# A change to a kernel

A Trainium2 kernel in raw Bass. Each change is traced through the code before it is run; then its result is given, and at the end why.

## The inputs

From the reference program:

~~~python
kernel_name = 'mk_conv_preact_d4_conv_nhwc128_r4_915453'
~~~

The reference program's inputs, by name, type and shape:

~~~text
x: float32 [16, 28, 28, 32]
L0_conv_w_qkv: float32 [32, 96]
L0_conv_b_qkv: float32 [96]
L0_conv_w_proj: float32 [32, 32]
L0_conv_b_proj: float32 [32]
L1_conv_w1: float32 [4, 8, 8]
L1_conv_dw: float32 [3, 3, 1, 32]
L1_conv_in_proj_w: float32 [64, 32]
L1_conv_conv1d_w: float32 [32, 3]
L1_conv_conv1d_b: float32 [32]
L1_conv_x_proj_w: float32 [24, 32]
L1_conv_dt_proj_w: float32 [32, 8]
L1_conv_dt_proj_b: float32 [32]
L1_conv_A_log: float32 [32, 8]
L1_conv_D_param: float32 [32]
L1_conv_out_proj_w: float32 [32, 32]
L1_conv_gamma: float32 [32]
L1_conv_beta: float32 [32]
L1_conv_w2: float32 [4, 8, 8]
L1_conv_wout: float32 [4, 8, 8]
L2_conv_Wa1: float32 [32, 16]
L2_conv_ba1: float32 [16]
L2_conv_Wa2: float32 [32, 16]
L2_conv_ba2: float32 [16]
L2_conv_Wb1: float32 [32, 16]
L2_conv_bb1: float32 [16]
L2_conv_Wb2: float32 [32, 16]
L2_conv_bb2: float32 [16]
L2_conv_ln2_g: float32 [16]
L2_conv_ln2_b: float32 [16]
L2_conv_Wg: float32 [32, 32]
L2_conv_bg: float32 [32]
L2_conv_Wz: float32 [16, 32]
L2_conv_bz: float32 [32]
L3_conv_Wix: float32 [32, 32]
L3_conv_Wim: float32 [32, 32]
L3_conv_Wfx: float32 [32, 32]
L3_conv_Wfm: float32 [32, 32]
L3_conv_Wcx: float32 [32, 32]
L3_conv_Wcm: float32 [32, 32]
L3_conv_Wox: float32 [32, 32]
L3_conv_Wom: float32 [32, 32]
L3_conv_bi: float32 [1, 32]
L3_conv_bf: float32 [1, 32]
L3_conv_bc: float32 [1, 32]
L3_conv_bo: float32 [1, 32]
~~~

## The kernel

This version passes the check below. Parts that the changes do not touch are left out, as marked.

~~~python
import numpy as np
import concourse.bass as bass
from concourse import mybir
from contextlib import ExitStack
F32 = mybir.dt.float32
BF16 = mybir.dt.bfloat16
ALU = mybir.AluOpType
ACT = mybir.ActivationFunctionType
AX = mybir.AxisListType
P = 128
B, H, W, C = 16, 28, 28, 32
G = P // C
J = B // G
T = H * W
N = J * T
SP = 7
LP = T // SP
WS = 7
WT = WS * WS
WP = 64
NH, HD = 4, 8
NW = W // WS
ST = WS * W
NS = N // ST
R, DS = 8, 8
C2 = 16
HT = T // 2
EPS = 1e-5
SCALE = HD ** -0.5
(U_Q, U_K, U_V, U_P, U_A, U_B, U_G, U_X, U_M) = (0, 1, 2, 3, 4, 5, 6, 7, 11)
(U_Z, U_X2, U_WO, U_OUT, U_U, U_CV, U_DL, NU) = (15, 16, 17, 18, 19, 22, 31, 32)
def build(nc, a, out):
    ctx = ExitStack()
    with ctx:
        def sb(name, shape, stack=ctx, dtype=F32):
            return stack.enter_context(nc.sbuf_tensor(name, shape, dtype))
        def sem(name):
            return ctx.enter_context(nc.semaphore(name))
        X = sb("X", [P, N])
        XN = sb("XN", [P, J * 30 * 30])
        BD = sb("BD", [P, NU, P])
        WBC = sb("WBC", [P, 2, 3 * C])
        sel = sb("sel", [3 * C, DS, P], ctx, BF16)
        ident = sb("ident", [P, P])
        bd = sb("bd", [P, G])
        m16 = sb("m16", [P, 16])
        mask8 = sb("mask8", [P, NH])
        m8 = sb("m8", [P, 8])
        maskz = sb("maskz", [P, G])
        WZ = sb("WZ", [P, 2, P])
        VB = sb("VB", [P, P])
        BL = sb("BL", [3, G, C])
        half3 = sb("half3", [3, 1])
        BAB = sb("BAB", [P, 2, C])
        epsc = sb("epsc", [P, 1])
        vec = sb("vec", [P, 16])
        (V_BQ, V_BK, V_BV, V_BP, V_CB, V_DTB, V_D, V_GA, V_BE, V_BG, V_BZ, V_LG, V_BQS, V_BZF, V_BO) = range(15)
        lnb = sb("lnb", [C2, 1])
        Aneg = sb("Aneg", [P, DS])
        W4 = sb("W4", [P, NU, C])
        wzraw = sb("wzraw", [P, C])
        wzs = sb("wzs", [P, C])
# ... lines 63 to 66 left out
        pairs = [ctx.enter_context(nc.psum_tensor(f"pair{i}", [P, 2, 512], F32)) for i in range(4)]
        banks = [pairs[i // 2][:, i % 2, :] for i in range(8)]
        TRB = 5
        setup = ExitStack()
        NB = sb("NB", [P, 18, C], setup)
        TB = sb("TB", [P, 18, C], setup)
        W8 = sb("W8", [P, 3, 8], setup)
        W8X = sb("W8X", [P, C], setup)
        DW = sb("DW", [P, 9], setup)
        C1 = sb("C1", [P, 3], setup)
        AL = sb("AL", [P, DS], setup)
        AE = sb("AE", [P, DS], setup)
        WIN = sb("WIN", [P, 1, C], setup)
# ... lines 80 to 82 left out
        XT = sb("XT", [P, J, G, SP, C], raw)
        XS = sb("XS", [P, J, SP, G, C], raw)
# ... lines 85 to 93 left out
        PT = sb("PT", [P, 2, 2, 2, P], att)
        AO = sb("AO", [P, 2, ST], att)
# ... lines 96 to 101 left out
        NA = 4
        S1 = sb("S1", [P, T + 2], ssm)
        DL = sb("DL", [P, 2, T], ssm)
# ... lines 105 to 108 left out
        NHC = 4
# ... lines 110 to 112 left out
        US = sb("US", [P, J, T], ssm)
        ZS = sb("ZS", [P, J, T], ssm)
        X2 = sb("X2", [P, J, T], ssm)
        YA = sb("YA", [P, 2, T], ssm)
        DU = sb("DU", [P, T], ssm)
# ... lines 118 to 126 left out
        XR = sb("XR", [P, 2, H, J, 32], tri)
# ... lines 128 to 133 left out
        ZT = sb("ZT", [P, 14 * P], tri)
        Gt = sb("Gt", [P, J, T], tri)
        Y = sb("Y", [P, J, T], tri)
# ... lines 137 to 139 left out
        gates = sb("gates", [P, 2, 5, 112], rec)
        hst = sb("hst", [P, 2, 112], rec)
        prods = sb("prods", [P, 2, 112], rec)
# ... lines 143 to 156 left out
        s_hf = sem("s_hf")
# ... lines 158 to 162 left out
        s_xn = sem("s_xn")
        def sems(names):
            return [sem(n) for n in names.split()]
        qk_d, v_r, s_r, t_r, av_r, pj_r, q_r, k_r, exp_r, ring_r = sems("qk_d v_r s_r t_r av_r pj_r q_r k_r exp_r ring_r")
        xw_r, km_r, pn_r, max_r, sub_r, sum_r, rec_r, ao_r, x1_r = sems("xw_r km_r pn_r max_r sub_r sum_r rec_r ao_r x1_r")
        PRODUCTS = "conv x2 u z delta xB xC out var wout".split()
        p_ = {n: sem("p_" + n) for n in PRODUCTS + ["B", "C"]}
        c_ = {n: sem("c_" + n) for n in PRODUCTS}
        a_e, a_u, a_l, a_w, a_da, a_rs = sems("a_e a_u a_l a_w a_da a_rs")
        v_b, v_s, v_c, v_cc, v_dl, v_du, v_y1, v_y2, v_nt1 = sems("v_b v_s v_c v_cc v_dl v_du v_y1 v_y2 v_nt1")
        g_ya, g_ml, g_cw, g_mid, g_low, g_nt0, g_nt2, s1z = sems("g_ya g_ml g_cw g_mid g_low g_nt0 g_nt2 s1z")
        t_pr, t_g, t_z, t_t, t_o, t_sg, t_gd, t_za, t_q, t_r1, t_r2 = sems("t_pr t_g t_z t_t t_o t_sg t_gd t_za t_q t_r1 t_r2")
        t_te, t_xr, t_p1, t_zc, t_c, t_v, t_n, t_y, t_x3, t_pp, t_zz = sems("t_te t_xr t_p1 t_zc t_c t_v t_n t_y t_x3 t_pp t_zz")
        r_z, r_zo, r_t, r_x, r_g, r_go, r_th = sems("r_z r_zo r_t r_x r_g r_go r_th")
        r_in, r_1, r_c, r_h, r_te, r_o = sems("r_in r_1 r_c r_h r_te r_o")
        s_out = [sem("s_out0"), sem("s_out1")]
        block = ctx.enter_context(nc.Block())
        def strip(s):
            return bass.ds(s * ST, ST)
        def windows(ap):
            return ap.rearrange("p (r w c) -> p w r c", r=WS, w=NW)
        def bcast(ap, axis, n):
            ap = ap.unsqueeze(axis)
            shape = list(ap.shape)
            shape[axis] = n
            return ap.broadcast_to(shape)
        def flat(buf):
            return buf[:, :, :].rearrange("p b t -> p (b t)")
        def evac_in(eng, q):
            n, stop = 4 * q, 4 * q + 4
            while n < stop:
                j, s = divmod(n, SP)
                m = min(stop - n, SP - s)
                src = banks[q][:, LP * (n % 4):LP * (n % 4 + m)].rearrange("p (s t) -> p s t", s=m)
                dst = X[:, T * j:T * j + T].rearrange("p (t s) -> p s t", s=SP)[:, s:s + m]
                ins = (eng.activation(dst, src, ACT.Copy) if eng is nc.scalar else eng.tensor_copy(dst, src))
                n += m
            ins.then_inc(s_ev, 1)
        def halves(ap):
            return ap.rearrange("p (h t) -> p h t", h=2)
        PAIR = dict(B=0, C=1, conv=2, u=2, delta=2, xC=2, xB=3, wout=3, out=3, var=3, z=3, x2=3)
        def result(name):
            return pairs[PAIR[name]][:, :, 0:HT]
        FACTORS = (0, 1, 4, 5)
        LAST = (6, 7, 2, 3)
        def take_z(eng, g, columns):
            first = 4 - 4 * (g % 2)
            for b in columns:
                dst = Zc[32 * b:32 * b + H, :, C2 * g:C2 * g + C2].rearrange("p j c -> p c j")
                src = banks[first + b][32 * b:32 * b + H, 0:448].rearrange("p (c j) -> p c j", c=C2)
                ins = eng.activation(dst, src, ACT.Copy) if eng is nc.scalar else eng.tensor_copy(dst, src)
            return ins
        def parts(i):
            return [b if 0 <= b < J else None for b in (i + 2, i + 1, i, i - 1, i - 2)]
        def upper(ap):
            return ap.bitcast(BF16).rearrange("p (t two) -> p t two", two=2)[:, :, 1]
        SSM_STEPS = range(-2, J + 2)
        def rep(dram, off, rows, cols, stride):
            return bass.AP(dram.tensor, off, [[0, G], [stride, rows], [1, cols]])
        loads = {}
        def load(eng, dst, src, stage=1):
            s = s_wp if eng is nc.gpsimd else s_w[stage]
            eng.dma_start(dst, src).then_inc(s, 16)
            loads[s.name] = loads.get(s.name, 0) + 1
        def col(eng, k, name, off=0, stage=1):
            load(eng, vec[:, k:k + 1], bass.AP(a[name].tensor, off, [[0, G], [1, C], [1, 1]]), stage)
        def loaded(eng, stage):
            for s in (s_w[stage], s_wp)[0:2 - min(stage, 1)]:
                eng.wait_ge(s, 16 * loads[s.name])
        @block.sync
        def _(eng):
# ... lines 234 to 257 left out
            def w4(u, name, cols=C, stride=C, c0=0):
                load(eng, W4[:, u, c0:c0 + cols], rep(a[name], 0, C, cols, stride), 2)
# ... lines 260 to 263 left out
            for k, m in enumerate("oifc"):
                w4(U_X + k, f"L3_conv_W{m}x")
                w4(U_M + k, f"L3_conv_W{m}m")
            load(eng, wzraw[:, :], bass.AP(a["L2_conv_Wz"].tensor, 0, [[0, 8], [C, C2], [1, C]]), 2)
            with nc.allow_non_contiguous_dma(reason="small per-channel vectors"):
                col(eng, V_BG, "L2_conv_bg", stage=2)
                col(eng, V_BO, "L3_conv_bo", stage=2)
                load(eng, vec[:, V_LG:V_LG + 1], bass.AP(a["L2_conv_ln2_g"].tensor, 0, [[0, 8], [1, C2], [1, 1]]), 2)
            for k, m in enumerate(("ba1", "ba2", "bb1", "bb2")):
                load(eng, BAB[:, k // 2, C2 * (k % 2):C2 * (k % 2) + C2], bass.AP(a["L2_conv_" + m].tensor, 0, [[0, P], [1, C2]]), 2)
            for k, m in enumerate("ifc"):
                load(eng, BL[k:k + 1, :, :], bass.AP(a["L3_conv_b" + m].tensor, 0, [[0, 1], [0, G], [1, C]]), 2)
            ov = out.rearrange("b h w c -> (b h w c)").rearrange("(r p c) -> p r c", p=112, c=C)
            def store(t, par):
                eng.wait_ge(r_o, t + 1)
                eng.dma_start(ov[:, bass.ds(t * 4, 4), :], Os[:, par]).then_inc(s_out[par], 16)
            with eng.Fori(0, H // 2) as it:
                store(it * 2, 0)
                store(it * 2 + 1, 1)
            for p_ in range(2):
                eng.wait_ge(s_out[p_], 16 * (H // 2))
        @block.gpsimd
        def _(eng):
            eng.memset(NB[:, 16:18, :], 0.0).then_inc(s_z0, 1)
            eng.memset(ident[:, :], 0.0).then_inc(s_mk, 1)
            for m in (bd, m16, m8):
                eng.memset(m[:, :], 1.0).then_inc(s_mk, 1)
            eng.wait_ge(s_mk, 4)
            eng.affine_select(out=ident[:, :], in_=ident[:, :], compare_op=ALU.not_equal, fill=1.0,
                              base=0, pattern=[[-1, P]], channel_multiplier=1).then_inc(s_mk, 1)
            for m, w, n in ((bd, 32, G), (m16, 8, 16), (m8, 16, 8)):
                eng.affine_select(out=m[:, :], in_=m[:, :], compare_op=ALU.is_ge, fill=0.0,
                                  base=0, pattern=[[-w, n]], channel_multiplier=1).then_inc(s_mk, 1)
            eng.memset(half3[:, :], 0.5).then_inc(s_hf, 1)
            eng.wait_ge(s_hf, 1)
            eng.affine_select(out=half3[:, :], in_=half3[:, :], compare_op=ALU.not_equal, fill=1.0,
                              base=-2, pattern=[[0, 1]], channel_multiplier=1).then_inc(s_hf, 1)
            eng.wait_ge(s_mk, 8)
            for m, w, n in ((bd, 32, G), (m16, 8, 16), (m8, 16, 8)):
                eng.affine_select(out=m[:, :], in_=m[:, :], compare_op=ALU.is_ge, fill=0.0,
                                  base=w - 1, pattern=[[w, n]], channel_multiplier=-1).then_inc(s_mk, 1)
            with nc.allow_non_contiguous_dma(reason="small per-channel vectors"):
                for k in range(3):
                    col(eng, V_BQ + k, "L0_conv_b_qkv", C * k, stage=0)
                col(eng, V_BP, "L0_conv_b_proj", stage=0)
            eng.wait_ge(s_ev, 8)
# ... lines 310 to 312 left out
            def pool_att(s, par):
# ... lines 314 to 330 left out
                if cur:
                    for g in range(G):
                        eng.wait_ge(rec_r, 4 * s + g + 1)
                        pg = Pr[:, par, g, :, 0:WT]
                        eng.tensor_tensor(pg, pg, bcast(rc[:, g, :], 2, WT), ALU.mult).then_inc(pn_r, 1)
            for s in (-1, 0, 1, 2):
                pool_att(s, s % 2)
# ... lines 338 to 345 left out
            def pool_ssm(i):
                f, k, c, m, w = parts(i)
                def add(n):
                    if c is None:
                        return
                    eng.wait_ge(v_c, DS * c + n + 1)
                    if n > 1:
                        eng.wait_ge(g_ya, (DS - 1) * c + n - 1)
                    y = YA[:, c % 2, :]
                    eng.tensor_tensor(y, y, hC[:, n % NHC, :], ALU.add).then_inc(g_ya, 1)
                def split(s, name):
                    if k is None:
                        return
                    eng.wait_ge(c_[name], k + 1)
                    two, one = BCf[0:2 * C, k % 2, s, :], BCf[0:C, k % 2, s, :]
                    eng.tensor_tensor(two, two, upper(two), ALU.subtract).then_inc(g_mid, 1)
                    eng.wait_ge(g_mid, 2 * k + s + 1)
                    eng.tensor_tensor(one, one, upper(one), ALU.subtract).then_inc(g_low, 1)
                if w is not None and w < J - 1:
                    eng.wait_ge(v_nt1, w + 1)
# ... lines 366 to 404 left out
        def _(eng):
            chain = [0]
            def link(ins):
                chain[0] += 1
                ins.then_inc(s_a, 1)
                eng.wait_ge(s_a, chain[0])
# ... lines 411 to 416 left out
            def gn(layer):
                eng.wait_ge(s_mv, layer + 1)
                if layer:
                    eng.wait_ge(s_xn, J * layer)
                link(eng.activation(lnv[:, :], mv[:, :, 1], ACT.Ln, bias=epsc[:, 0:1]))
                eng.activation(rstd[:, :], lnv[:, :], ACT.Exp, scale=-0.5).then_inc(s_rs, 1)
            gn(0)
            loaded(eng, 0)
            eng.wait_ge(s_mk2, 2)
            def act_att(s, par):
# ... lines 427 to 431 left out
                if nxt:
# ... lines 433 to 435 left out
                    eng.activation(Qw[:, np_, :, 0:WT].rearrange("p w (r c) -> p w r c", r=WS),
                                   windows(banks[4][:, 0:ST]), ACT.Identity,
                                   bias=vec[:, V_BQS:V_BQS + 1], scale=SCALE).then_inc(q_r, 1)
                    if not fixed or s >= 1:
                        eng.wait_ge(km_r, s)
                    eng.activation(Ks[:, np_].rearrange("p w (r c) -> p w r c", r=WS),
                                   windows(banks[4][:, ST:2 * ST]), ACT.Identity,
                                   bias=vec[:, V_BK:V_BK + 1]).then_inc(k_r, 1)
                for g in range(G):
                    if prv:
# ... lines 446 to 480 left out
            def act_ssm(i):
                f, k, c, m, w = parts(i)
                q = None if k is None else k % 2
                def decays(*states):
                    if c is None:
                        return
                    for n in states:
                        if DS * c + n >= NA:
                            eng.wait_ge(v_s, DS * c + n - NA + 1)
                        eng.activation(dA[:, n % NA, :], DL[:, c % 2, :], ACT.Exp, scale=Aneg[:, n:n + 1]).then_inc(a_da, 1)
                if c is not None:
                    eng.wait_ge(v_dl, c + 1)
                decays(0, 1)
                if k is not None:
# ... lines 495 to 497 left out
                    eng.activation(halves(sp[:, SP_E, :]), result("delta"), ACT.Abs, bias=vec[:, V_DTB:V_DTB + 1])
                    eng.activation(halves(sp[:, SP_M, :]), result("delta"), ACT.Relu, bias=vec[:, V_DTB:V_DTB + 1]).then_inc(c_["delta"], 1)
                    for s, name in enumerate(("xB", "xC")):
                        eng.wait_ge(p_[name], k + 1)
# ... lines 502 to 504 left out
                if k is not None:
                    eng.wait_ge(c_["delta"], k + 1)
                    eng.activation(sp[:, SP_E, :], sp[:, SP_E, :], ACT.Exp, scale=-1.0).then_inc(a_e, 1)
                decays(2, 3)
                if k is not None:
                    eng.wait_ge(a_e, k + 1)
                    eng.activation(sp[:, SP_U, :], sp[:, SP_E, :], ACT.Identity, bias=1.0).then_inc(a_u, 1)
                if m is not None:
                    eng.wait_ge(p_["out"], m + 1)
# ... lines 514 to 522 left out
                if m is not None:
                    eng.wait_ge(p_["var"], m + 1)
                    eng.activation(halves(lv[:, :]), result("var"), ACT.Ln, bias=epsc[:, 0:1]).then_inc(c_["var"], 1)
                if k is not None:
                    eng.wait_ge(a_l, k + 1)
                    eng.activation(sp[:, SP_W, :], sp[:, SP_L, :], ACT.Exp, scale=-1.0).then_inc(a_w, 1)
                if m is not None:
                    eng.wait_ge(c_["var"], m + 1)
                    eng.activation(rs[:, :], lv[:, :], ACT.Exp, scale=-0.5).then_inc(a_rs, 1)
                decays(6, 7)
                if f is not None:
# ... lines 534 to 539 left out
                    eng.wait_ge(p_["u"], f + 1)
                    eng.activation(halves(US[:, f, :]), result("u"), ACT.Silu, bias=vec[:, V_CB:V_CB + 1]).then_inc(c_["u"], 1)
                    eng.wait_ge(p_["z"], f + 1)
                    eng.activation(halves(ZS[:, f, :]), result("z"), ACT.Silu).then_inc(c_["z"], 1)
# ... lines 544 to 550 left out
            for n in range(14):
# ... lines 552 to 555 left out
                if 3 <= n < 11:
                    m = n - 3
                    eng.wait_ge(t_g, m + 1)
                    eng.activation(flat(Gt)[:, m * HT:(m + 1) * HT], banks[2 + m % 2][:, 0:HT], ACT.Sigmoid,
                                   bias=vec[:, V_BG:V_BG + 1]).then_inc(t_gd, 1)
            for g in range(G):
                eng.wait_ge(t_z, g + 1)
# ... lines 563 to 568 left out
            eng.wait_ge(t_v, G)
            eng.activation(zst[:, 2], zst[:, 1], ACT.Ln, bias=epsc[:, 0:1], scale=1.0 / C2).then_inc(t_r1, 1)
            eng.wait_ge(t_r1, 1)
            eng.activation(zst[:, 3], zst[:, 2], ACT.Exp, scale=-0.5).then_inc(t_r2, 1)
            for n in range(4):
                eng.wait_ge(t_t, n + 1)
                m = min(4, 14 - 4 * n) * P
                eng.activation(ZT[:, 512 * n:512 * n + m], banks[4 + n % 2][:, 0:m], ACT.Copy).then_inc(t_te, 1)
            gn(3)
            def act_step(t, par):
                eng.wait_ge(r_z, t + 1)
                if not isinstance(t, int) or t >= 2:
                    eng.wait_ge(r_h, t - 1)
                eng.activation(gates[:, par, 1:4].rearrange("p k n -> p (k n)"), banks[par][:, 0:336], ACT.Tanh).then_inc(r_g, 1)
                eng.wait_ge(r_zo, t + 1)
                eng.activation(gates[:, par, 0, :], banks[6 + par][:, 0:112], ACT.Tanh, bias=vec[:, V_BO:V_BO + 1]).then_inc(r_go, 1)
                eng.wait_ge(r_c, t + 1)
                eng.activation(tcn[:, :], gates[:, 1 - par, 4, :], ACT.Tanh, scale=0.5).then_inc(r_th, 1)
            act_step(0, 0)
            act_step(1, 1)
            with eng.Fori(1, H // 2) as it:
                act_step(it * 2, 0)
                act_step(it * 2 + 1, 1)
        @block.tensor
        def _(eng):
            eng.wait_ge(s_mk, 11)
# ... lines 595 to 603 left out
            def pe_att(s, par):
# ... lines 605 to 628 left out
                if nxt:
# ... lines 630 to 635 left out
                    eng.matmul(banks[4][:, 0:ST], BD[:, U_Q, :], XN[:, strip(s + 1)], start=True, stop=True)
                    eng.matmul(banks[4][:, ST:2 * ST], BD[:, U_K, :], XN[:, strip(s + 1)], start=True, stop=True).then_inc(qk_d, 1)
                def project():
                    eng.wait_ge(ao_r, s - 1)
                    if nxt:
                        eng.wait_ge(k_r, s + 2)
                    elif s > NS:
                        eng.wait_ge(x1_r, NS - 1)
                    eng.matmul(banks[4][:, 0:ST], BD[:, U_P, :], AO[:, par, :], start=True, stop=True).then_inc(pj_r, 1)
                last = fixed and s == NS
                base = 6 * (s - 1) + 4 - (2 if last else 0)
                def transposes(g):
                    eng.wait_ge(pn_r, 4 * (s - 1) + g + 1)
                    if g == 0:
                        eng.wait_ge(ring_r, base if last else base - 2)
                    elif g == 1:
                        eng.wait_ge(ring_r, base)
                    else:
                        eng.wait_ge(ring_r, base + g - 1)
                    bk = banks[5 + (par + 1 + g) % 2]
                    for k in range(4):
# ... lines 657 to 659 left out
                def av(g):
                    eng.wait_ge(ring_r, base + g + 1)
                    if g == 0 and (not fixed or s >= 2):
                        eng.wait_ge(ao_r, s - 1)
                    for w in range(NW):
                        for e in range(2):
                            ins = eng.matmul(banks[7][C * g:C * g + C, WT * w:WT * w + WT], Vst[:, np_, w, g, e, :],
                                             PT[:, g % 2, w // 2, e, 64 * (w % 2):64 * (w % 2) + WT],
                                             start=(e == 0), stop=(e == 1))
                    ins.then_inc(av_r, 1)
# ... lines 670 to 688 left out
                if nxt:
                    eng.wait_ge(xw_r, s + 2)
                    if prv:
                        eng.wait_ge(ring_r, base + 3)
                    for w in range(NW):
                        ins = eng.matmul(banks[5 + (par + 1) % 2][:, P * w:P * w + P], xw[:, np_, w].rearrange("p u k -> p (u k)"),
# ... lines 695 to 707 left out
            def claim(name):
                last = [n for n in order if PAIR[n] == PAIR[name]]
                if last:
                    eng.wait_ge(c_[last[-1]], order.count(last[-1]))
                order.append(name)
            def product(name, w, rhs):
                claim(name)
                for h in range(2):
                    ins = eng.matmul(result(name)[0:w.shape[-1], h, :], w, rhs[:, HT * h:HT * h + HT], start=True, stop=True)
                ins.then_inc(p_[name], 1)
# ... lines 718 to 720 left out
                def spread(name, n):
                    if c is None or n < 0:
                        return
                    s = "BC".index(name)
                    eng.wait_ge(g_low, 2 * c + s + 1)
                    eng.wait_ge((v_b, v_c)[s], DS * c + n)
                    for h in range(2):
                        ins = eng.matmul(result(name)[:, h, :], sel[:, n, :], upper(BCf[:, c % 2, s, HT * h:HT * h + HT]),
                                         start=True, stop=True)
                    ins.then_inc(p_[name], 1)
# ... lines 731 to 743 left out
                def inner(first, last):
                    if f is None:
                        return
                    if first == 0:
                        eng.wait_ge(c_["conv"], f + 1)
                        claim("u")
                    for n in range(first, last):
                        h, tap = divmod(n, 3)
                        ins = eng.matmul(result("u")[:, h, :], BD[:, U_U + tap, :], S1[:, HT * h + tap:HT * h + tap + HT],
                                         start=(tap == 0), stop=(tap == 2))
                    if last == 6:
                        ins.then_inc(p_["u"], 1)
                def slot(n):
                    spread("B", n)
                    spread("C", n - 1)
# ... lines 759 to 803 left out
            for n in range(14):
# ... lines 805 to 815 left out
                if 3 <= n < 11:
# ... lines 817 to 819 left out
                    eng.matmul(banks[2 + m % 2][:, 0:HT].rearrange("p (y x) -> p y x", x=W), BD[:, U_G, :],
                               XR[:, 0, 14 * (m % 2):14 * (m % 2) + 14, m // 2, 0:W], start=True, stop=True).then_inc(t_g, 1)
            eng.wait_ge(t_sg, 14)
            for g in range(G):
# ... lines 824 to 844 left out
            for n in range(8):
                q, par = n % 4, n // 4
                m = min(4, 14 - 4 * q) * P
                eng.wait_ge(t_te, q + 1)
                if n >= 4:
                    eng.wait_ge(t_y, n - 3)
                eng.matmul(banks[LAST[n % 4]][:, 0:m], WZ[:, par, :], ZT[:, 512 * q:512 * q + m],
                           start=True, stop=True).then_inc(t_o, 1)
            def residual(q):
                if q >= 2:
                    eng.wait_ge(r_te, q - 1)
                for k in range(4):
                    ins = eng.transpose(banks[2 + q % 2][0:112, P * k:P * k + P], X[:, 112 * (4 * q + k):112 * (4 * q + k) + 112], ident[:, :])
                ins.then_inc(r_x, 1)
            def biases(t, par):
                if not isinstance(t, int) or t >= 2:
                    eng.wait_ge(r_g, t - 1)
                eng.matmul(banks[par][:, 0:336].rearrange("p (k n) -> p k n", k=3), BL[:, :, :].rearrange("k g c -> k (g c)"),
                           bcast(ident[0:3, 0:3], 2, 112), start=True, stop=False, skip_group_check=True)
            def inputs(t, par):
                if not isinstance(t, int) or t >= 2:
                    biases(t, par)
                zb = banks[par]
                xt = XN[:, 0:N].rearrange("p (b t) -> p b t", b=J)[:, :, bass.ds(t * W, W)]
                if not isinstance(t, int) or t >= 2:
                    eng.wait_ge(r_go, t - 1)
                for k in range(1, 4):
                    eng.matmul(zb[:, 112 * k - 112:112 * k].rearrange("p (b n) -> p b n", b=J), BD[:, U_X + k, :], xt,
                               start=False, stop=False, skip_group_check=True)
                eng.matmul(banks[6 + par][:, 0:112].rearrange("p (b n) -> p b n", b=J), BD[:, U_X, :], xt,
                           start=True, stop=False, skip_group_check=True)
            def recur(t, par):
                zb = banks[par]
                if not isinstance(t, int) or t >= 1:
                    eng.wait_ge(r_h, t)
                else:
                    eng.wait_ge(r_in, 1)
                for k in range(1, 4):
                    ins = eng.matmul(zb[:, 112 * k - 112:112 * k], BD[:, U_M + k, :], hst[:, 1 - par, :], start=False, stop=True,
                                     skip_group_check=True)
                ins.then_inc(r_z, 1)
                eng.matmul(banks[6 + par][:, 0:112], BD[:, U_M, :], hst[:, 1 - par, :], start=False, stop=True,
                           skip_group_check=True).then_inc(r_zo, 1)
            def turn(t, par):
                eng.wait_ge(r_h, t + 1)
                if not isinstance(t, int) or t >= 2:
                    eng.wait_ge(r_o, t - 1)
                eng.transpose(banks[4 + par][0:112, 0:P], hst[:, par, :], ident[:, :]).then_inc(r_t, 1)
            biases(0, 0)
            biases(1, 1)
            eng.wait_ge(s_xn, 4 * J)
            inputs(0, 0)
            recur(0, 0)
            residual(0)
            inputs(1, 1)
            for t in range(1, 7):
                recur(t, t % 2)
                residual(t)
                turn(t - 1, 1 - t % 2)
                inputs(t + 1, 1 - t % 2)
            with eng.Fori(3, H // 2 - 1) as it:
                recur(it * 2 + 1, 1)
                turn(it * 2, 0)
                inputs(it * 2 + 2, 0)
                recur(it * 2 + 2, 0)
                turn(it * 2 + 1, 1)
                inputs(it * 2 + 3, 1)
            recur(H - 1, 1)
            turn(H - 2, 0)
            turn(H - 1, 1)
        @block.vector
        def _(eng):
            chain = [0]
            def link(ins):
                chain[0] += 1
                ins.then_inc(s_v, 1)
                eng.wait_ge(s_v, chain[0])
# ... lines 922 to 928 left out
            def column_stats(j):
                for h in range(2):
                    ins = eng.bn_stats(stats[:, j, h, :], X[:, T * j + HT * h:T * j + HT * h + HT])
                return ins
            def gn_stats(layer, first=0):
                if layer:
                    eng.wait_ge(s_xn, J * layer)
                for j in range(first, J):
                    ins = column_stats(j)
                link(ins)
                for j in range(J):
                    ins = eng.bn_aggr(mv[:, j, :], stats[:, j].rearrange("p h s -> p (h s)"))
                ins.then_inc(s_mv, 1)
                eng.wait_ge(s_mv, layer + 1)
            def gn_apply(layer, dst):
                eng.wait_ge(s_rs, layer + 1)
                for j in range(J):
                    src = X[:, T * j:T * j + T]
                    d = dst(j)
                    if len(d.shape) == 3:
                        src = src.rearrange("p (y x) -> p y x", y=H)
                    eng.tensor_scalar(d, src, mv[:, j, 0:1], rstd[:, j:j + 1], ALU.subtract, ALU.mult).then_inc(s_xn, 1)
            eng.wait_ge(s_ev, 8)
            gn_stats(0)
            eng.wait_ge(s_mk, 11)
            loaded(eng, 0)
            def spread_weights(u0, u1):
                return eng.tensor_tensor(BD[:, u0:u1, :].rearrange("p u (g c) -> p u g c", g=G), bcast(W4[:, u0:u1, :], 2, G),
                                         bcast(bcast(bd[:, :], 1, u1 - u0), 3, C), ALU.mult)
            eng.tensor_scalar(vec[:, V_BQS:V_BQS + 1], vec[:, V_BQ:V_BQ + 1], SCALE, None, ALU.mult)
            eng.tensor_reduce(mask8[:, :], m16[:, :].rearrange("p (g h) -> p h g", g=G), AX.X, ALU.add)
            spread_weights(U_Q, U_P + 1)
            gn_apply(0, lambda j: XN[:, T * j:T * j + T])
            loaded(eng, 1)
            eng.wait_ge(s_hf, 2)
            link(eng.tensor_tensor(maskz[:, :], m8[:, 0:4], m8[:, 4:8], ALU.add))
            for k, dst in ((0, W8X[:, :]), (1, NB[:, 1, :]), (2, NB[:, 2, :])):
                ins = eng.tensor_tensor(dst.rearrange("p (h i) -> p h i", h=4), bcast(W8[:, k, :], 1, 4), bcast(mask8[:, :], 2, 8), ALU.mult)
            link(ins)
            for k in range(3):
                eng.tensor_scalar(NB[:, 4 + k, :], WIN[:, 0, :], C1[:, k:k + 1], None, ALU.mult)
            for k in range(9):
                ins = eng.tensor_scalar(NB[:, 7 + k, :], W8X[:, :], DW[:, k:k + 1], None, ALU.mult)
            link(ins)
            link(eng.transpose(TB[:, :, :].rearrange("p u c -> p (u c)"), NB[:, :, :].rearrange("p u c -> p (u c)")))
            assert chain[0] == TRB
            link(eng.tensor_reduce(omean[:, :], TB[:, 3, :], AX.X, ALU.add))
            link(eng.tensor_scalar(omean[:, :], omean[:, :], 1.0 / C, None, ALU.mult))
            link(eng.tensor_scalar(TB[:, 3, :], TB[:, 3, :], omean[:, 0:1], None, ALU.subtract))
# ... lines 978 to 994 left out
            def dve_att(s, par):
# ... lines 996 to 1000 left out
                if cur:
                    for part in range(2):
# ... lines 1003 to 1007 left out
                        for g in groups:
# ... lines 1009 to 1011 left out
                            eng.tensor_tensor(Ts[:, g, :, :], banks[g][:, 0:392].rearrange("p (m k) -> p m k", k=WT),
                                              bcast(mx[:, g, :], 2, WT), ALU.subtract).then_inc(sub_r, 1)
                if prv2:
                    eng.wait_ge(pj_r, s - 1)
                    xs = X[:, strip(s - 2)]
                    eng.scalar_tensor_tensor(xs, banks[4][:, 0:ST], vec[:, V_BP:V_BP + 1], xs, ALU.add, ALU.add).then_inc(x1_r, 1)
                if cur:
                    for g in range(G):
# ... lines 1020 to 1026 left out
                if prv:
                    eng.wait_ge(av_r, 4 * s)
                    eng.tensor_scalar(windows(AO[:, np_, :]), banks[7][:, 0:ST].rearrange("p (w r c) -> p w r c", w=NW, r=WS),
                                      vec[:, V_BV:V_BV + 1], None, ALU.add).then_inc(ao_r, 1)
            for s in (0, 1, 2):
                dve_att(s, s % 2)
# ... lines 1033 to 1038 left out
                    for j in ((0, 1), (2,))[s - 15]:
                        eng.wait_ge(x1_r, NS // J * (j + 1))
                        column_stats(j)
            eng.wait_ge(x1_r, NS)
            gn_stats(1, first=J - 1)
            eng.wait_ge(s_bd, 1)
            img = XN[:, :].rearrange("p (b y x) -> p b y x", b=J, y=30)
            gn_apply(1, lambda j: img[:, j, 1:29, 1:29])
            loaded(eng, 2)
            eng.tensor_scalar(W4[:, U_X:U_X + 3, :], W4[:, U_X:U_X + 3, :], 0.5, None, ALU.mult)
            eng.tensor_scalar(W4[:, U_M:U_M + 3, :], W4[:, U_M:U_M + 3, :], 0.25, None, ALU.mult)
            eng.tensor_scalar(W4[:, U_M + 3, :], W4[:, U_M + 3, :], 0.5, None, ALU.mult)
            eng.tensor_scalar(vec[:, V_BO:V_BO + 1], vec[:, V_BO:V_BO + 1], 0.5, None, ALU.mult)
            link(eng.tensor_scalar(BL[:, :, :], BL[:, :, :], half3[:, 0:1], None, ALU.mult))
            spread_weights(U_A, U_Z)
            eng.memset(WZ[:, :, :], 0.0)
            link(eng.tensor_scalar(wzs[:, :], wzraw[:, :], vec[:, V_LG:V_LG + 1], None, ALU.mult))
            for par in range(2):
                rows = slice(64 * par, 64 * par + 64)
                eng.tensor_tensor(WZ[rows, par].rearrange("p (g c) -> p g c", g=G), bcast(wzs[rows], 1, G), bcast(maskz[rows], 2, C), ALU.mult)
            def dve_ssm(i):
                f, k, c, m, w = parts(i)
                def times_b(n):
                    eng.wait_ge(p_["B"], DS * c + n + 1)
                    eng.wait_ge(v_du, c + 1)
                    if DS * c + n >= 2:
                        eng.wait_ge(v_s, DS * c + n - 1)
                    eng.tensor_tensor(halves(dBu[:, n % 2, :]), halves(DU[:, :]), result("B"), ALU.mult).then_inc(v_b, 1)
                def scan(n):
                    eng.wait_ge(v_b, DS * c + n + 1)
                    eng.wait_ge(a_da, DS * c + n + 1)
                    if DS * c + n >= 2:
                        eng.wait_ge(v_c, DS * c + n - 1)
                    eng.tensor_tensor_scan(Hs[:, n % 2, :], dA[:, n % NA, :], dBu[:, n % 2, :], 0.0, ALU.mult, ALU.add).then_inc(v_s, 1)
                def times_c(n):
                    eng.wait_ge(p_["C"], DS * c + n + 1)
                    eng.wait_ge(v_s, DS * c + n + 1)
                    if n == 0:
                        dst = YA[:, c % 2, :]
                    else:
                        dst = hC[:, n % NHC, :]
                        before = (DS - 1) * c + n - NHC if n > NHC else (DS - 1) * c + min(n - NHC, 0)
                        if before > 0:
                            eng.wait_ge(g_ya, before)
                    eng.tensor_tensor(halves(dst), halves(Hs[:, n % 2, :]), result("C"), ALU.mult).then_inc(v_c, 1)
                def slot(n):
                    if c is not None:
                        times_b(n)
                        if n:
                            times_c(n - 1)
                        scan(n)
# ... lines 1090 to 1108 left out
                if m is not None:
                    eng.wait_ge(g_ya, (DS - 1) * (m + 1))
                    if m:
                        eng.wait_ge(v_y2, m)
                    eng.scalar_tensor_tensor(y1[:, :], US[:, m, :], vec[:, V_D:V_D + 1], YA[:, m % 2, :], ALU.mult, ALU.add).then_inc(v_y1, 1)
                    eng.wait_ge(v_y1, m + 1)
                    if m:
# ... lines 1116 to 1120 left out
                if k is not None:
                    eng.wait_ge(a_u, k + 1)
                    eng.scalar_tensor_tensor(sp[:, SP_C, :], sp[:, SP_U, :], 1.0, sp[:, SP_E, :], ALU.subtract, ALU.subtract).then_inc(v_cc, 1)
                if w is not None:
                    eng.wait_ge(p_["wout"], w + 1)
# ... lines 1126 to 1131 left out
                if k is not None:
                    eng.wait_ge(g_ml, k + 1)
                    eng.wait_ge(g_cw, k + 1)
                    if k >= 2:
                        eng.wait_ge(a_da, DS * (k - 1))
                    eng.tensor_tensor(DL[:, k % 2, :], sp[:, SP_M, :], sp[:, SP_C, :], ALU.subtract).then_inc(v_dl, 1)
                if k is not None:
                    eng.wait_ge(v_dl, k + 1)
# ... lines 1140 to 1150 left out
            for n in range(14):
# ... lines 1152 to 1154 left out
                eng.tensor_tensor(p1[:, n % 4].rearrange("p (m c) -> p m c", m=16), banks[FACTORS[n % 4]][:, :].rearrange("p (m c) -> p m c", m=16),
                                  bcast(BAB[:, n // 7, :], 1, 16), ALU.add).then_inc(t_p1, 1)
            for s in range(G + 1):
                if s < G:
# ... lines 1159 to 1164 left out
                    link(eng.tensor_reduce(zst[:, 0, g, :], zg, AX.X, ALU.add))
                    eng.scalar_tensor_tensor(zg, bcast(zst[:, 0, g, :], 2, C2), -1.0 / C2, zg, ALU.mult, ALU.add).then_inc(t_c, 1)
                if s:
                    g = s - 1
# ... lines 1169 to 1172 left out
            for q in range(4):
                cols = slice(8 * q, min(8 * q + 8, H))
                zq = Zc[:, cols, :].rearrange("p j (g c) -> p j g c", g=G)
                eng.tensor_tensor(zq, zq, bcast(zst[:, 3, :, cols].rearrange("p g j -> p j g"), 3, C2), ALU.mult).then_inc(t_n, 1)
            eng.wait_ge(t_gd, 8)
            for n in range(8):
# ... lines 1179 to 1184 left out
                Yj, Gj = [m[:, :, :, js].rearrange("p b i j -> p j b i") for m in (Yv, Gv)]
                eng.scalar_tensor_tensor(Yj, src, vec[:, V_BZF:V_BZF + 1], Gj, ALU.add, ALU.mult).then_inc(t_y, 1)
            eng.memset(hst[:, :, :], 0.0)
            eng.memset(gates[:, 0, 4, :], 0.0).then_inc(r_in, 1)
            eng.wait_ge(t_y, 8)
            for j in range(J):
                xs = X[:, T * j:T * j + T]
# ... lines 1192 to 1197 left out
            gn_apply(3, lambda j: XN[:, T * j:T * j + T])
            eng.wait_ge(r_in, 1)
            Rv = Rt[:, :, :].rearrange("p (g m) c -> p m g c", g=G)
            def output(t, par):
                eng.wait_ge(r_t, t + 1)
                if isinstance(t, int) and t < 7:
                    eng.wait_ge(r_te, t + 1)
                if not isinstance(t, int) or t >= 2:
                    eng.wait_ge(s_out[par], (t - par) * 8)
                eng.scalar_tensor_tensor(Os[:, par].rearrange("p g c -> p (g c)"), banks[4 + par][0:112, 0:P], 0.5,
                                         Rt[:, bass.ds(t * 4, 4), :].rearrange("p g c -> p (g c)"), ALU.mult, ALU.add).then_inc(r_o, 1)
            def dve_step(t, par):
                eng.wait_ge(r_g, t + 1)
                eng.scalar_tensor_tensor(prods[:, :, :], gates[:, par, 1:3, :], 1.0, gates[:, par, 3:5, :],
                                         ALU.add, ALU.mult).then_inc(r_1, 1)
                eng.wait_ge(r_1, t + 1)
                eng.scalar_tensor_tensor(gates[:, 1 - par, 4, :], prods[:, 1, :], 0.5, prods[:, 0, :],
                                         ALU.mult, ALU.add).then_inc(r_c, 1)
                if not isinstance(t, int) or t >= 1:
                    output(t - 1, 1 - par)
                eng.wait_ge(r_go, t + 1)
                eng.wait_ge(r_th, t + 1)
                eng.scalar_tensor_tensor(hst[:, par, :], gates[:, par, 0, :], 1.0, tcn[:, :], ALU.add, ALU.mult).then_inc(r_h, 1)
            for t in range(8):
                dve_step(t, t % 2)
                if t < 7:
                    eng.wait_ge(r_x, t + 1)
                    eng.tensor_copy(Rv[:, 4 * t:4 * t + 4], banks[2 + t % 2][0:112, :].rearrange("p (m g c) -> p m g c", m=4, g=G)).then_inc(r_te, 1)
            with eng.Fori(4, H // 2) as it:
                dve_step(it * 2, 0)
                dve_step(it * 2 + 1, 1)
            output(H - 1, 1)
_INS = ['x', 'L0_conv_w_qkv', 'L0_conv_b_qkv', 'L0_conv_w_proj', 'L0_conv_b_proj', 'L1_conv_w1', 'L1_conv_dw',
        'L1_conv_in_proj_w', 'L1_conv_conv1d_w', 'L1_conv_conv1d_b', 'L1_conv_x_proj_w', 'L1_conv_dt_proj_w',
        'L1_conv_dt_proj_b', 'L1_conv_A_log', 'L1_conv_D_param', 'L1_conv_out_proj_w', 'L1_conv_gamma', 'L1_conv_beta',
        'L1_conv_w2', 'L1_conv_wout', 'L2_conv_Wa1', 'L2_conv_ba1', 'L2_conv_Wa2', 'L2_conv_ba2', 'L2_conv_Wb1',
        'L2_conv_bb1', 'L2_conv_Wb2', 'L2_conv_bb2', 'L2_conv_ln2_g', 'L2_conv_ln2_b', 'L2_conv_Wg', 'L2_conv_bg',
        'L2_conv_Wz', 'L2_conv_bz', 'L3_conv_Wix', 'L3_conv_Wim', 'L3_conv_Wfx', 'L3_conv_Wfm', 'L3_conv_Wcx',
        'L3_conv_Wcm', 'L3_conv_Wox', 'L3_conv_Wom', 'L3_conv_bi', 'L3_conv_bf', 'L3_conv_bc', 'L3_conv_bo']
def kernel(**inputs):
# ... lines 1238 to 1241 left out
    for name in _INS:
        v = np.ascontiguousarray(inputs[name])
        arrays[f"in_{name}"] = v
        aps[name] = nc.dram_tensor(f"in_{name}", v.shape, mybir.dt.from_np(v.dtype), kind="ExternalInput").ap()
    out = nc.dram_tensor("out", (B, H, W, C), F32, kind="ExternalOutput").ap()
# ... lines 1247 to 1250 left out
~~~

## The check

Each version is built for the chip and then run in the instruction-level simulator with its race detector on. The run must end, and the outputs must be finite and agree with the reference within bounds. A version can fail by a data race, a semaphore race, a deadlock, NaN or inf, wrong values, a read of memory that it has not written, or a refusal by the build. The simulator fills memory that was never written with NaN and refuses most reads of bytes that still belong to an earlier tile.

## Change 1, to the kernel above

~~~diff
--- before.py
+++ after.py
@@ -49,8 +49,8 @@
         maskz = sb("maskz", [P, G])
         WZ = sb("WZ", [P, 2, P])
         VB = sb("VB", [P, P])
-        BL = sb("BL", [3, G, C])
-        half3 = sb("half3", [3, 1])
+        BL = sb("BL", [3 * C, G, C])
+        pick = sb("pick", [3 * C, 3, 112], ctx, BF16)
         BAB = sb("BAB", [P, 2, C])
         epsc = sb("epsc", [P, 1])
         vec = sb("vec", [P, 16])
@@ -173,8 +173,8 @@
         g_ya, g_ml, g_cw, g_mid, g_low, g_nt0, g_nt2, s1z = sems("g_ya g_ml g_cw g_mid g_low g_nt0 g_nt2 s1z")
         t_pr, t_g, t_z, t_t, t_o, t_sg, t_gd, t_za, t_q, t_r1, t_r2 = sems("t_pr t_g t_z t_t t_o t_sg t_gd t_za t_q t_r1 t_r2")
         t_te, t_xr, t_p1, t_zc, t_c, t_v, t_n, t_y, t_x3, t_pp, t_zz = sems("t_te t_xr t_p1 t_zc t_c t_v t_n t_y t_x3 t_pp t_zz")
-        r_z, r_zo, r_t, r_x, r_g, r_go, r_th = sems("r_z r_zo r_t r_x r_g r_go r_th")
-        r_in, r_1, r_c, r_h, r_te, r_o = sems("r_in r_1 r_c r_h r_te r_o")
+        r_zf, r_zi, r_zc, r_zo, r_t, r_x, r_gf, r_gi, r_g, r_go, r_th = sems("r_zf r_zi r_zc r_zo r_t r_x r_gf r_gi r_g r_go r_th")
+        r_in, r_1, r_2, r_c, r_h, r_te, r_o = sems("r_in r_1 r_2 r_c r_h r_te r_o")
         s_out = [sem("s_out0"), sem("s_out1")]
         block = ctx.enter_context(nc.Block())
         def strip(s):
@@ -271,8 +271,11 @@
                 load(eng, vec[:, V_LG:V_LG + 1], bass.AP(a["L2_conv_ln2_g"].tensor, 0, [[0, 8], [1, C2], [1, 1]]), 2)
             for k, m in enumerate(("ba1", "ba2", "bb1", "bb2")):
                 load(eng, BAB[:, k // 2, C2 * (k % 2):C2 * (k % 2) + C2], bass.AP(a["L2_conv_" + m].tensor, 0, [[0, P], [1, C2]]), 2)
+            eng.wait_ge(s_hf, 1)
             for k, m in enumerate("ifc"):
-                load(eng, BL[k:k + 1, :, :], bass.AP(a["L3_conv_b" + m].tensor, 0, [[0, 1], [0, G], [1, C]]), 2)
+                for piece in range(3):
+                    row = C * piece + k
+                    load(eng, BL[row:row + 1, :, :], bass.AP(a["L3_conv_b" + m].tensor, 0, [[0, 1], [0, G], [1, C]]), 2)
             ov = out.rearrange("b h w c -> (b h w c)").rearrange("(r p c) -> p r c", p=112, c=C)
             def store(t, par):
                 eng.wait_ge(r_o, t + 1)
@@ -294,10 +297,7 @@
             for m, w, n in ((bd, 32, G), (m16, 8, 16), (m8, 16, 8)):
                 eng.affine_select(out=m[:, :], in_=m[:, :], compare_op=ALU.is_ge, fill=0.0,
                                   base=0, pattern=[[-w, n]], channel_multiplier=1).then_inc(s_mk, 1)
-            eng.memset(half3[:, :], 0.5).then_inc(s_hf, 1)
-            eng.wait_ge(s_hf, 1)
-            eng.affine_select(out=half3[:, :], in_=half3[:, :], compare_op=ALU.not_equal, fill=1.0,
-                              base=-2, pattern=[[0, 1]], channel_multiplier=1).then_inc(s_hf, 1)
+            eng.memset(BL[:, :, :], 0.0).then_inc(s_hf, 1)
             eng.wait_ge(s_mk, 8)
             for m, w, n in ((bd, 32, G), (m16, 8, 16), (m8, 16, 8)):
                 eng.affine_select(out=m[:, :], in_=m[:, :], compare_op=ALU.is_ge, fill=0.0,
@@ -576,12 +576,16 @@
                 eng.activation(ZT[:, 512 * n:512 * n + m], banks[4 + n % 2][:, 0:m], ACT.Copy).then_inc(t_te, 1)
             gn(3)
             def act_step(t, par):
-                eng.wait_ge(r_z, t + 1)
                 if not isinstance(t, int) or t >= 2:
                     eng.wait_ge(r_h, t - 1)
-                eng.activation(gates[:, par, 1:4].rearrange("p k n -> p (k n)"), banks[par][:, 0:336], ACT.Tanh).then_inc(r_g, 1)
+                eng.wait_ge(r_zf, t + 1)
+                eng.activation(gates[:, par, 2, :], banks[par][:, 112:224], ACT.Tanh, scale=0.5).then_inc(r_gf, 1)
+                eng.wait_ge(r_zi, t + 1)
+                eng.activation(gates[:, par, 1, :], banks[par][:, 0:112], ACT.Tanh, scale=0.5).then_inc(r_gi, 1)
+                eng.wait_ge(r_zc, t + 1)
+                eng.activation(gates[:, par, 3, :], banks[par][:, 224:336], ACT.Tanh).then_inc(r_g, 1)
                 eng.wait_ge(r_zo, t + 1)
-                eng.activation(gates[:, par, 0, :], banks[6 + par][:, 0:112], ACT.Tanh, bias=vec[:, V_BO:V_BO + 1]).then_inc(r_go, 1)
+                eng.activation(gates[:, par, 0, :], banks[6 + par][:, 0:112], ACT.Tanh, bias=vec[:, V_BO:V_BO + 1], scale=0.5).then_inc(r_go, 1)
                 eng.wait_ge(r_c, t + 1)
                 eng.activation(tcn[:, :], gates[:, 1 - par, 4, :], ACT.Tanh, scale=0.5).then_inc(r_th, 1)
             act_step(0, 0)
@@ -859,8 +863,8 @@
             def biases(t, par):
                 if not isinstance(t, int) or t >= 2:
                     eng.wait_ge(r_g, t - 1)
-                eng.matmul(banks[par][:, 0:336].rearrange("p (k n) -> p k n", k=3), BL[:, :, :].rearrange("k g c -> k (g c)"),
-                           bcast(ident[0:3, 0:3], 2, 112), start=True, stop=False, skip_group_check=True)
+                eng.matmul(banks[par][:, 0:336], upper(BL[:, :, :].rearrange("k g c -> k (g c)")),
+                           pick[:, :, :].rearrange("k q n -> k (q n)"), start=True, stop=False, skip_group_check=True)
             def inputs(t, par):
                 if not isinstance(t, int) or t >= 2:
                     biases(t, par)
@@ -879,10 +883,9 @@
                     eng.wait_ge(r_h, t)
                 else:
                     eng.wait_ge(r_in, 1)
-                for k in range(1, 4):
-                    ins = eng.matmul(zb[:, 112 * k - 112:112 * k], BD[:, U_M + k, :], hst[:, 1 - par, :], start=False, stop=True,
-                                     skip_group_check=True)
-                ins.then_inc(r_z, 1)
+                for k, done in ((2, r_zf), (1, r_zi), (3, r_zc)):
+                    eng.matmul(zb[:, 112 * k - 112:112 * k], BD[:, U_M + k, :], hst[:, 1 - par, :], start=False, stop=True,
+                               skip_group_check=True).then_inc(done, 1)
                 eng.matmul(banks[6 + par][:, 0:112], BD[:, U_M, :], hst[:, 1 - par, :], start=False, stop=True,
                            skip_group_check=True).then_inc(r_zo, 1)
             def turn(t, par):
@@ -960,7 +963,6 @@
             spread_weights(U_Q, U_P + 1)
             gn_apply(0, lambda j: XN[:, T * j:T * j + T])
             loaded(eng, 1)
-            eng.wait_ge(s_hf, 2)
             link(eng.tensor_tensor(maskz[:, :], m8[:, 0:4], m8[:, 4:8], ALU.add))
             for k, dst in ((0, W8X[:, :]), (1, NB[:, 1, :]), (2, NB[:, 2, :])):
                 ins = eng.tensor_tensor(dst.rearrange("p (h i) -> p h i", h=4), bcast(W8[:, k, :], 1, 4), bcast(mask8[:, :], 2, 8), ALU.mult)
@@ -1045,11 +1047,14 @@
             img = XN[:, :].rearrange("p (b y x) -> p b y x", b=J, y=30)
             gn_apply(1, lambda j: img[:, j, 1:29, 1:29])
             loaded(eng, 2)
-            eng.tensor_scalar(W4[:, U_X:U_X + 3, :], W4[:, U_X:U_X + 3, :], 0.5, None, ALU.mult)
-            eng.tensor_scalar(W4[:, U_M:U_M + 3, :], W4[:, U_M:U_M + 3, :], 0.25, None, ALU.mult)
-            eng.tensor_scalar(W4[:, U_M + 3, :], W4[:, U_M + 3, :], 0.5, None, ALU.mult)
             eng.tensor_scalar(vec[:, V_BO:V_BO + 1], vec[:, V_BO:V_BO + 1], 0.5, None, ALU.mult)
-            link(eng.tensor_scalar(BL[:, :, :], BL[:, :, :], half3[:, 0:1], None, ALU.mult))
+            link(eng.tensor_scalar(W4[:, U_M:U_M + 4, :], W4[:, U_M:U_M + 4, :], 0.5, None, ALU.mult))
+            bl = BL[:, :, :].rearrange("p g c -> p (g c)")
+            link(eng.tensor_tensor(bl[0:2 * C], bl[0:2 * C], upper(bl[0:2 * C]), ALU.subtract))
+            link(eng.tensor_tensor(bl[0:C], bl[0:C], upper(bl[0:C]), ALU.subtract))
+            for q in range(3):
+                rows = slice(C * q, C * q + C)
+                eng.tensor_copy(pick[rows], bcast(ident[rows, C * q:C * q + 3], 2, 112))
             spread_weights(U_A, U_Z)
             eng.memset(WZ[:, :, :], 0.0)
             link(eng.tensor_scalar(wzs[:, :], wzraw[:, :], vec[:, V_LG:V_LG + 1], None, ALU.mult))
@@ -1207,10 +1212,15 @@
                 eng.scalar_tensor_tensor(Os[:, par].rearrange("p g c -> p (g c)"), banks[4 + par][0:112, 0:P], 0.5,
                                          Rt[:, bass.ds(t * 4, 4), :].rearrange("p g c -> p (g c)"), ALU.mult, ALU.add).then_inc(r_o, 1)
             def dve_step(t, par):
+                eng.wait_ge(r_gf, t + 1)
+                eng.scalar_tensor_tensor(prods[:, 1, :], gates[:, par, 2, :], 1.0, gates[:, par, 4, :],
+                                         ALU.add, ALU.mult).then_inc(r_1, 1)
+                eng.wait_ge(r_gi, t + 1)
                 eng.wait_ge(r_g, t + 1)
-                eng.scalar_tensor_tensor(prods[:, :, :], gates[:, par, 1:3, :], 1.0, gates[:, par, 3:5, :],
-                                         ALU.add, ALU.mult).then_inc(r_1, 1)
+                eng.scalar_tensor_tensor(prods[:, 0, :], gates[:, par, 1, :], 1.0, gates[:, par, 3, :],
+                                         ALU.add, ALU.mult).then_inc(r_2, 1)
                 eng.wait_ge(r_1, t + 1)
+                eng.wait_ge(r_2, t + 1)
                 eng.scalar_tensor_tensor(gates[:, 1 - par, 4, :], prods[:, 1, :], 0.5, prods[:, 0, :],
                                          ALU.mult, ALU.add).then_inc(r_c, 1)
                 if not isinstance(t, int) or t >= 1:
~~~

### Trace

**1. The hunks, in order.**
- `BL` grows from [3,G,C] to [96,4,32] fp32; `half3` goes; `pick` [96,3,112] bf16 is new.
- `r_z` becomes `r_zf`, `r_zi`, `r_zc`; `r_gf`, `r_gi`, `r_2` are added.
- Sync: waits `s_hf >= 1`, then nine loads into `BL` rows 32·piece+k.
- GpSimd: the `half3` code is replaced by a memset of `BL` that increments `s_hf` once.
- `act_step`: one Tanh over `banks[par][:, 0:336]` becomes three, each with its own wait; `scale=0.5` on f, i, o.
- `biases`: bf16 matmul of `upper(BL)` with `pick`.
- `recur`: order k = 2, 1, 3, one increment per matmul.
- Vector: `wait_ge(s_hf, 2)` removed.
- Vector: weight scalings changed, `BL` split into bf16 pieces, `pick` filled from `ident`.
- `dve_step`: the product is split in two, with `r_1` and `r_2`.

**2. Space and semaphores.** `BL` stays at 4·32·4 = 512 bytes per partition; `pick` adds 336·2 = 672 bytes. The total cannot be formed, since allocations are left out. Five semaphores are added net. The printed lists hold about 120 names, against the 256 per core that the Trainium skill's "Trainium Architecture — The Big Picture" gives; some declarations are not printed.

**3. `s_hf` and the fill of `BL`.** One increment: `memset(BL[:, :, :], 0.0).then_inc(s_hf, 1)`. One wait: sync's `wait_ge(s_hf, 1)`. The old wait for 2 is removed, so no wait is left unmet. The loads write rows 0,1,2, 32,33,34, 64,65,66, all below 96, after the memset. They are counted in `loads` before the vector block is traced, so `loaded(eng, 2)` covers them. All 96 rows are written before vector reads them.

**4. The split of `BL`.** Rows 0..63 subtract their upper half, then rows 0..31 do so again; each step is closed by `link`. Rows 64..66 give the high piece, rows 32..34 the middle, rows 0..2 the low. Both inputs of each op start at partition 0. Input and output are the same elements, one fp32 and one its upper bf16 half. Sum of three `upper` pieces restores the bias to about 24 bits.

**5. `pick`.** For q = 0, 1, 2: rows 0:32, 32:64, 64:96, source `ident[rows, 32q:32q+3]` broadcast to [32,3,112]. So `pick[32q+k, k, :] = 1`. All 96 rows are written. Vector waited `s_mk >= 11` before, so `ident` is complete. The copies carry no increment, but later vector instructions do (`link(... wzs ...)`), and PE's first `biases(0, 0)` follows many waits on later vector semaphores, among them `t_y` in the `LAST` loop. The matmul is lhsT [96,128] bf16, rhs [96,336] bf16, output [128,336] fp32 within one bank: column block k receives bias k. Both operands have the same dtype and start partition.

**6. The scalings.** Units: U_X..U_X+3 = o,i,f,c inputs; U_M likewise. Old: Wx·0.5, Wm·0.25, bias·0.5 for o,i,f; c had Wx·1, Wm·0.5, bias·1. New: Wx·1, Wm·0.5, bias·1 with `scale=0.5` in the activation for i and f: the same. For o: 0.5·in + `V_BO`, which is still halved: the same. For c: no scale, Wm·0.5: the same. Block 0:112 is k=1 (i, `gates` 1), 112:224 is f (`gates` 2), 224:336 is c (`gates` 3). The values agree with the old version.

**7. `dve_step` counts.** At step t: `r_gf`, `r_gi`, `r_g` reach t+1, `r_1` and `r_2` reach t+1. `prods` is rewritten at t+1 after `r_gf >= t+2`, which follows `r_zf`, PE's `wait_ge(r_h, t+1)`, `r_th` and `r_c`; so the read of `prods` at t is done. `gates[:, par, 4]` at t was written by the `r_c` op of t−1, reached through the same chain. At t = 0 it is the memset, covered by `wait_ge(r_in, 1)`. At t = 27 every count ends at 28. No wait exceeds its increments.

**8. `biases` against the earlier reads.** `biases(t)` waits `r_g >= t-1`. `r_g` now rides on the third Tanh of step t−2. The first two Tanh reads of that bank precede it in the ScalarE queue, which "PSUM — Partial Sum Buffer" in the Trainium skill calls strict FIFO. Vector also waited on `r_gf` and `r_gi` of t−2 before `r_h >= t-1`, which PE met in `recur(t-1)`. The overwrite with `start=True` is ordered.

**9. `recur` against `act_step` in `banks[par]`.** Does ScalarE read the bank while PE still writes it? Step t = 0, par = 0, PE issues:
- k=2: `zb[:, 112:224]`, then `r_zf` = 1;
- k=1: `zb[:, 0:112]`, then `r_zi` = 1;
- k=3: `zb[:, 224:336]`, then `r_zc` = 1.

There is no wait between these three matmuls. ScalarE does `eng.wait_ge(r_zf, t + 1)` and reads `banks[par][:, 112:224]`. At t = 0 it has no other wait. Nothing orders that read against the matmuls k=1 and k=3: ScalarE waits for `r_zi` and `r_zc` only after it, and PE waits for no `r_gf` before them. All three ranges lie in bank 0 (columns 0..335 of 512) on all 128 partitions, so in all four quadrants.

The PSUM page cited in step 8 states that two engines on one bank and quadrant at once raise `PSUM_COLLISION`, and that disjoint columns of the bank collide as well. The old code avoided this: `ins.then_inc(r_z, 1)` sat on the last of the three matmuls. Likewise the second Tanh, after `r_zi`, reads columns 0:112 unordered against the k=3 write. The same pattern repeats at t = 1 in bank 1, at t = 14 in bank 0 and at t = 27 in bank 1; the extra `wait_ge(r_h, t - 1)` concerns an earlier step and does not cover it.

**10. Remaining places.** `banks[6 + par]` keeps its single `r_zo` after the last write, and `inputs` still waits `r_go >= t-1`; no overlap there. The accumulation bits hold: only `biases` uses `start=True` in `banks[par]`, and the reordering touches disjoint columns. Lines of act_ssm, dve_ssm and pe_ssm are left out and are not touched by the diff.

**11. Weighing.** Shapes, values, first writes and semaphore counts close in steps 2 to 8. The missing order in step 9 is present on every schedule, from t = 0 of the recurrence: a ScalarE read of `banks[0]` with two TensorE writes to the same bank unordered against it. A build refusal over the strided bf16 weights is not supported by any rule found. The version is expected to fail as a PSUM bank conflict, a data race. A pass would need the detector to go by bytes alone.

Verdict before the run: it fails with a data race (chance of passing: 10 in 100).

### Result

The version failed with a data race.

~~~text
PsumBankConflict: PSUM bank conflict (core 0): Activation READ(pair0) and the earlier PE WRITE(pair0) both use PSUM bank 0, partitions 0-31, and nothing orders them: the earlier instruction is PE instruction #1811 and engine Activation is only synchronized with PE instructions through #1809.
Prior Instruction I-2699 :  PE Matmult out=[dt.float32@pair0_set+224:[[1024, 128], [1, 112]]] in=[dt.float32@hst_set+112:[[224, 128], [1, 112]], dt.float32@BD_set+1792:[[4096, 128], [1, 128]]] start_tensor_calc=False stop_tensor_calc=True tile_size=(128, 128) tile_position=(0, 0)  update:S[r_zc]++1
Current Instruction I-1086 : ACT Activation wait:S[r_zf]>=1 out=[dt.float32@gates_set+224:[[1120, 128], [1, 112]]] in=[dt.float32@pair0_set+112:[[1024, 128], [1, 112]], 0, 0.5, 0] func=ActivationFunctionType.Tanh  update:S[r_gf]++1
~~~

## Trying a fix

Step 9 found it: the reader is the f Tanh, released by r_zf>=1 (PE through #1809); the writer is the k=3 matmul #1811, which increments r_zc. Waiting for r_zc before the first Tanh covers the second as well and leaves both splits in place.

~~~diff
--- before.py
+++ after.py
@@ -579,4 +579,5 @@
                 if not isinstance(t, int) or t >= 2:
                     eng.wait_ge(r_h, t - 1)
+                eng.wait_ge(r_zc, t + 1)
                 eng.wait_ge(r_zf, t + 1)
                 eng.activation(gates[:, par, 2, :], banks[par][:, 112:224], ACT.Tanh, scale=0.5).then_inc(r_gf, 1)
~~~

The r_zc wait puts all three recurrent matmuls before every Tanh read of banks[par]. PE needs only r_h >= t to issue them, and nothing in ScalarE's step t comes before that, so no cycle forms. No count or space changes. The remaining risk is a fault hidden until now in the bf16 bias path or the counts of the loop; steps 4 to 8 found none. Chance of passing: 88 in 100.

The patched version passed the check.

The run confirms that the `r_zc` wait cures the conflict; the patched version was not run on a chip. "leaves both splits in place" holds in effect only for the split of the Tanh and of the product, where `r_gf` still releases the f product before the other two Tanh have ended. Of the split of `r_z` only the text stays: the first Tanh no longer overlaps the later gate matmuls, and the `r_zf` and `r_zi` waits after it add no order. "PE needs only r_h >= t" is false: t = 0 waits `r_in`, and the preceding `inputs(t, par)` waits `r_g` and `r_go`. The `r_g` and `r_go` waits concern step t-2, and `r_in` is raised by a memset before the recurrence, so no cycle forms.

## Why change 1 failed

The rule comes from the Trainium skill's "PSUM — Partial Sum Buffer": two engines on one bank and quadrant collide even at disjoint columns. In the original kernel `ins.then_inc(r_z, 1)` sat on the last of the three matmuls, so the single Tanh read the bank after every recurrent write to it.

By that page, an overlap on a chip raises `PSUM_COLLISION` and gives mostly wrong reads (not run).

The trace in hindsight. Step 9 decided it. Step 2's "about 120 names" is false: after the change the printed semaphore declarations hold 108 names. Step 5's wait on `t_y` (values 1 to 4 in the `LAST` loop) holds. Step 2 left the space total open because allocations are left out; the build succeeded, which settles space and the strided bf16 weights. Between two engines in PSUM the detector goes by bank and quadrant, not by bytes, which closes step 11's doubt. The failing run stopped before any outputs were compared. The patched version keeps the scalings of step 6 and the bias pieces of steps 4 and 5, and its outputs agreed with the reference within bounds.

To carry over. When one completion semaphore over several matmuls is split so that a reader can start earlier, list the PSUM bank of each output and check that every read is ordered, by a wait on one side or the other, against each matmul that writes its bank in the same quadrants, not only its columns. Disjoint columns of one bank and quadrant do not keep two engines apart; different quadrants or different banks do.
